# A change to a kernel

A Trainium2 kernel in raw Bass. Each change is traced through the code before it is run; then its result is given, and at the end why.

## The inputs

From the reference program:

~~~python
kernel_name = 'mk_seq_postln_d2_jaxref_r4_8a5948'
~~~

The reference program's inputs, by name, type and shape:

~~~text
L0_attn_x: float32 [4, 1024, 256]
L0_attn_Wq: float32 [256, 256]
L0_attn_Wk: float32 [256, 256]
L0_attn_Wv: float32 [256, 512]
L0_attn_Wg: float32 [256, 512]
L0_attn_Wgk1: float32 [256, 16]
L0_attn_Wgk2: float32 [16, 256]
L0_attn_bgk2: float32 [256]
L0_attn_Wo: float32 [512, 256]
L0_attn_rms_w: float32 [128]
L0_ffn_ln_gamma: float32 [256]
L0_ffn_ln_beta: float32 [256]
L0_ffn_router_w: float32 [8, 256]
L0_ffn_gate_up_w: float32 [8, 1536, 256]
L0_ffn_down_w: float32 [8, 256, 768]
L0_ffn_shared_gate_up_w: float32 [512, 256]
L0_ffn_shared_down_w: float32 [256, 256]
L1_attn_Wq: float32 [512, 256]
L1_attn_bq: float32 [512]
L1_attn_Wk: float32 [512, 256]
L1_attn_bk: float32 [512]
L1_attn_Wv: float32 [256, 256]
L1_attn_bv: float32 [256]
L1_attn_Wo: float32 [256, 256]
L1_attn_bo: float32 [256]
L1_attn_head_norm_w: float32 [16, 16]
L1_attn_lq1: float32 [16, 16]
L1_attn_lk1: float32 [16, 16]
L1_attn_lq2: float32 [16, 16]
L1_attn_lk2: float32 [16, 16]
L1_ffn_Wr: float32 [256, 8]
L1_ffn_Wi: float32 [8, 256, 256]
L1_ffn_Wo: float32 [8, 256, 256]
~~~

## The kernel

This version passes the check below. Parts that the changes do not touch are left out, as marked.

~~~python
from collections import namedtuple
from contextlib import ExitStack
import numpy as np
import concourse.bass as bass
from concourse import mybir
F32 = mybir.dt.float32
BF16 = mybir.dt.bfloat16
F32R = mybir.dt.float32r
I32 = mybir.dt.int32
U32 = mybir.dt.uint32
NT = 71
ALU = mybir.AluOpType
# ... lines 13 to 51 left out
    return e.activation(dst, tmp, ACT.Exp, scale=-0.5)
# ... lines 53 to 61 left out
    S = GLA(K.banks[0])
# ... lines 63 to 89 left out
    ST8 = sb("S", [128, 2, 2, 4, 128])
# ... lines 91 to 740 left out
def moe(nc, A, K, PS, D, own, before):
    ctx = ExitStack()
    S = MOE(K.banks[1])
# ... lines 744 to 773 left out
    W = K.W
# ... lines 775 to 1287 left out
    def pe(e):
# ... lines 1289 to 1296 left out
        def turn(t):
# ... lines 1298 to 1313 left out
        turn(AHEAD)
        up(AHEAD)
        turn(AHEAD + 1)
# ... lines 1317 to 1323 left out
        for t in range(AHEAD + 1, 8):
            if t < 7:
                turn(t + 1)
# ... lines 1327 to 1339 left out
            for k in HALF:
                a = e.matmul(PS[:, 6 + i, :], ONE[:], W.squares[i][:, k, :], start=k == 0, stop=k == 1)
            a.then_inc(S.pe_ww, 1)
        def up_place(s):
            return e.value_load(TI[0:1, s:s + 1], min_val=0, max_val=7 * 6144)
        def down_place(s):
            return e.value_load(TI[0:1, 72 + s:73 + s], min_val=0, max_val=7 * 3072)
        def down_rows(s, r):
            b, h, l = 3 * ((s + 1) % 2) + 2, HTH[s % 2], HTL[s % 2]
            if s == 0:
                e.wait_ge(S.m_ld_down, 128)
            if s + 2 >= NT:
                e.wait_ge(S.yo, s - 1)
            o = PS[:, b, 0:256]
            for i in range(6):
                if i in (0, 4):
                    e.wait_ge(S.ht, 2 * s + 1 + i // 4)
                for part in HALF:
                    e.matmul(o, h[:, 128 * i:128 * i + 128], high(r, 1536 * part + 256 * i, 256), start=i + part == 0, stop=False)
            for i in range(6):
                if i in (0, 4):
                    e.wait_ge(S.htl, 2 * s + 1 + i // 4)
                a = e.matmul(o, l[:, 128 * i:128 * i + 128], high(r, 256 * i, 256), start=False, stop=i == 5)
            a.then_inc(S.pe_dn, 1)
        turn_rows(0)
        turn_rows(1)
        down(7)
        e.wait_ge(S.te, 1)
        e.wait_ge(S.m_ld_we, 128)
        first = up_place(0)
        for s in range(NT + 2):
            b0, b1 = 3 * (s % 2), 3 * ((s + 1) % 2)
            if s < NT:
                r = first
                for c in HALF:
                    if s > 1:
                        e.wait_ge(S.htl, 2 * (s - 2) + 1 + c)
                    up_rows(PS[:, b0 + c, :], s, r, c)
                if s == 0:
                    e.wait_ge(S.sxa, 16)
                    up_rows(PS[:, 2, :], 0, r, 2).then_inc(S.pe_up, 1)
            if 0 < s < NT - 1:
                turn_rows(s + 1)
            if s + 1 < NT:
                first = up_place(s + 1)
            if s > 1:
                last = down_place(s - 2)
            if 0 < s < NT:
                if s > 2:
                    e.wait_ge(S.yo, s - 2)
                up_rows(PS[:, b0 + 2, :], s, r, 2).then_inc(S.pe_up, 1)
            if s == NT:
                row_lengths(0)
                row_lengths(1)
                e.wait_ge(S.hh, NT)
                down_rows(s - 2, last)
            if 0 < s <= NT:
                for i in range(6):
                    if i in (0, 4):
                        e.wait_ge(S.hs, 2 * s - 1 + i // 4)
                    a = e.transpose(PS[:, b1 + i // 4, 128 * (i % 4):128 * (i % 4) + 128], HI[:, 128 * i:128 * i + 128], idn[:])
                a.then_inc(S.pe_ht, 1)
            if s > 1 and s != NT:
                down_rows(s - 2, last)
    def done(e):
        e.wait_ge(K.cleared, 1)
        e.wait_ge(S.yo, NT)
        e.wait_ge(S.ww_cs, 3)
        e.wait_ge(y_st[0], nth(NT - 1))
        e.wait_ge(y_st[1], nth(NT - 2))
    side = dict(ahead_loads=ahead_loads, ahead_experts=ahead_experts, turned_x=turned_x, silu=silu, gate_up=gate_up, add_shared=add_shared,
                turn_x=turn_x, shared_up=shared_up, shared_down=shared_down)
    return namedtuple("Stage", "pe dve act pool sp done side")(pe, dve, act, pool, sp, done, namedtuple("Side", side)(**side))
ROPE = group("""r_ld_mrc r_mrc r_ld_v r_x0 r_x1 r_x2 r_x3 r_x4 r_x5 r_x6 r_x7 r_vs0 r_vs1 r_pp0 r_pp1 r_pp2
    r_vhi r_vlo r_mv r_rs r_nm r_xn pe_rx r_xhi r_xlo pe_ab tt r_sum r_hi r_lo r_lop pe_val r_val r_ones""")
F16 = mybir.dt.float16
FIRST = [("moments", 0, i) for i in QUAD] + [("root", 0, 0), ("norm", 0, 0)] + [("moments", 1, i) for i in QUAD] + [("turn", 0, 0), ("root", 1, 0), ("norm", 1, 0)]
on_pool = lambda i: i % 4 == 2
def low_made(S, i):
    made = [on_pool(n) for n in range(i + 1)]
# ... lines 1420 to 1426 stand in the diff
def rope(nc, A, K, PS, D, own, before):
    ctx = ExitStack()
    S = ROPE(K.banks[0])
    sb = lambda n, s, d=F32: ctx.enter_context(nc.sbuf_tensor(n, s, d))
    X = K.X
    XH, XO = sb("XH", [128, 2, 4096], F32R), sb("XO", [128, 2, 4096], F32R)
    NMR = sb("NMR", [128, 4])
    W = K.W
    WWH, WWL, CS = W.high, W.low, W.tables
    WV1, BV = sb("WV1", [128, 2, 256]), sb("BV", [128, 256])
    WVH, WVL = sb("WVH", [128, 2, 256], F32R), sb("WVL", [128, 2, 256], F32R)
    VS = [sb(f"VS{i}", [128, 4, 288]) for i in range(2)]
    BB = sb("BB", [128, 2, 4])
    NP = 3
    TT = [sb(f"TT{i}", [128, 4, 512]) for i in range(NP)]
    PP = [sb(f"PP{i}", [128, 2, 2, 512], F16) for i in range(NP)]
    x_in = D.XR[128:4224, :].rearrange("(p t) d -> p t d", p=128)
    x_ld, vs_st, pp_st = (S.r_x0, S.r_x1, S.r_x2, S.r_x3, S.r_x4, S.r_x5, S.r_x6, S.r_x7), (S.r_vs0, S.r_vs1), (S.r_pp0, S.r_pp1, S.r_pp2)
    nth = lambda t: 16 * (t // 2 + 1)
    place = lambda i: (i // 8, i // 2 % 2, i % 2, i // 4 % 2)
    ctx.close()
    def sp(e, fetch_first):
        leave(e, K, before)
        def residual(g):
            e.dma_start(X[:, 4 * g:4 * g + 4, :], x_in[:, 4 * g:4 * g + 4, :]).then_inc(x_ld[g], 16)
        residual(0)
        for d, n in ((BB, "bqk"), (WV1, "wv1"), (BV, "bv")):
            e.dma_start(d[:], A[n]).then_inc(S.r_ld_v, 16)
        for g in range(1, 8):
            residual(g)
        e.dma_start(K.MRF[:], A["c_mrc"]).then_inc(S.r_ld_mrc, 16)
        def store(i):
            b, qi, c, hf = place(i)
            e.wait_ge(*low_made(S, i))
            e.dma_start(D.PARTS[qi, b, c, :, :, 512 * hf:512 * hf + 512].rearrange("f p s -> p f s"),
                        PP[i % NP][:].rearrange("p a h s -> p (a h) s")).then_inc(pp_st[i % NP], 16)
        for i in range(32):
            if i > 0:
                store(i - 1)
            if i == 12:
                e.wait_ge(K.cleared, 2)
                for z, n in enumerate((3, 3, 2)):
                    e.wait_ge(pp_st[z], 16 * n)
            if 12 <= i < 27:
                fetch_first(e, (i - 12) // 5, (i - 12) % 5)
            if i % 4 == 3:
                b, q = i // 8, i // 4 % 2
                e.wait_ge(S.r_val, i // 2 + 1)
                e.dma_start(D.VP[b][:, 4 * q:4 * q + 4, :], VS[q][:]).then_inc(vs_st[q], 16)
        store(31)
    def pool(e):
        leave(e, K, before)
        clear(e, K, K.banks[1], 2)
        for i in range(32):
            z = TT[i % NP]
            for h, op in ((0, ALU.subtract), (1, ALU.add)):
                e.wait_ge(S.tt, 2 * i + h + 1)
                e.tensor_tensor(z[:, h, :], z[:, h, :], z[:, 2 + h, :], op).then_inc(S.r_sum, 1)
            for what, g, _ in ahead(i, 0):
                if what == "norm":
                    e.wait_ge(S.r_rs, g + 1)
                    e.wait_ge(S.r_xn, g)
                    e.tensor_tensor(NMR[:], K.ST[:, 0:4, 1], K.RS[:, 0:4], ALU.mult).then_inc(S.r_nm, 1)
            if i >= 1 and on_pool(i - 1):
                u = (i - 1) % NP
                e.wait_ge(S.r_hi, i - 1 + 1)
                e.tensor_tensor(PP[u][:, 1, :, :], TT[u][:, 0:2, :], PP[u][:, 0, :, :], ALU.subtract).then_inc(S.r_lop, 1)
    def act(e):
        leave(e, K, before)
        def sums(g, pair):
            e.wait_ge(x_ld[g], 16)
            for j in pair:
                c = 512 * g + 256 * (j % 2)
                n = own.act.on(e.activation(XH[:, j // 2, c:c + 256], X[:, 4 * g + j, :], ACT.Copy, accum_out=K.ST[:, j, 0:1]))
            return n
        def squares(g, pair):
            for j in pair:
                c = 512 * g + 256 * (j % 2)
                n = own.act.on(e.activation(XH[:, j // 2, c:c + 256], X[:, 4 * g + j, :], ACT.Square, bias=K.ST[:, j, 1:2], accum_out=K.ST[:, j, 2:3]))
            return n
        def bring(what, g, i):
            if what == "moments" and g > 1:
                if i < 2:
                    n = sums(g, (2 * i, 2 * i + 1))
                if i == 1:
                    e.wait_ge(own.act.sem, n)
                    n = own.act.on(e.activation(K.ST[:, 0:4, 1], K.ST[:, 0:4, 0], ACT.Copy, scale=-1.0 / 256))
                    e.wait_ge(own.act.sem, n)
                if i > 1:
                    n = squares(g, (2 * i - 4, 2 * i - 3))
                if i == 3:
                    e.wait_ge(own.act.sem, n)
            if what == "norm" and g > 1:
                e.wait_ge(S.r_nm, g - 1)
                for j in QUAD:
                    a = e.activation(X[:, 4 * g + j, :], X[:, 4 * g + j, :], ACT.Identity, bias=NMR[:, j:j + 1], scale=K.RS[:, j:j + 1])
                a.then_inc(S.r_xn, 1)
            if what == "root":
                if g < 2:
                    e.wait_ge(S.r_mv, g + 1)
                    if g == 1:
# ... lines 1528 to 1533 stand in the diff
                for k in HALF:
                    e.wait_ge(S.pe_rx, 2 * g + k + 1)
                    e.activation(XH[:, k, c], PS[:, 6 + k, :], ACT.Copy).then_inc(S.r_xhi, 1)
        def high(i):
            e.wait_ge(S.r_sum, 2 * i + 2)
            if i >= NP:
                e.wait_ge(pp_st[i % NP], 16 * (i // NP))
            e.activation(PP[i % NP][:, 0, :, :], TT[i % NP][:, 0:2, :], ACT.Copy).then_inc(S.r_hi, 1)
        e.preload_act_table_set("natural_log_exp_and_others")
        for what, g, i in FIRST:
            bring(what, g, i)
        e.wait_ge(S.r_ld_v, 48)
        e.activation(WVH[:], WV1[:], ACT.Copy).then_inc(S.r_vhi, 1)
        bring("moments", 2, 0)
        bring("moments", 2, 1)
        for i in range(32):
            for what, g, j in ahead(i, 0):
                bring(what, g, j)
            if i > 0:
                high(i - 1)
            if i == 3:
                e.wait_ge(S.r_ld_mrc, 16)
                e.activation(K.MR[:], K.MRF[:], ACT.Copy).then_inc(S.r_mrc, 1)
        high(31)
    def dve(e):
        leave(e, K, before)
        def bring(what, g, i):
            xs = [X[:, 4 * g + j, :] for j in range(4)]
            if what == "moments" and g < 2:
                e.wait_ge(x_ld[g], 16)
                own.dve.on(e.bn_stats(K.ST[:, i, :], xs[i]))
                if i == 3:
                    e.wait_ge(own.dve.sem, own.dve.n)
                    for j in QUAD:
                        a = e.bn_aggr(K.MV[:, j, :], K.ST[:, j, :])
                    a.then_inc(S.r_mv, 1)
            if what == "norm" and g < 2:
                e.wait_ge(S.r_rs, g + 1)
                xs = [X[:, 4 * g + j, :] for j in QUAD]
                layernorm_apply(e, K, xs, xs)[-1].then_inc(S.r_xn, 1)
            if what == "turn":
                c = slice(512 * g, 512 * g + 512)
                for k in HALF:
                    e.wait_ge(S.r_xhi, 2 * g + k + 1)
                    e.tensor_tensor(XO[:, k, c], PS[:, 6 + k, :], XH[:, k, c].bitcast(F32), ALU.subtract).then_inc(S.r_xlo, 1)
        def low(i):
            e.wait_ge(S.r_hi, i + 1)
            e.tensor_tensor(PP[i % NP][:, 1, :, :], TT[i % NP][:, 0:2, :], PP[i % NP][:, 0, :, :], ALU.subtract).then_inc(S.r_lo, 1)
        for q in HALF:
            e.memset(VS[q][:], 1.0).then_inc(S.r_ones, 1)
        for what, g, i in FIRST:
            bring(what, g, i)
        for i in range(32):
            b, qi, c, hf = place(i)
            ka = 2 * (i % 3)
            for h in HALF:
                for o, f in ((0, h), (1, 1 - h)):
                    e.wait_ge(S.pe_ab, 2 * i + o + 1)
                    if i >= NP:
                        e.wait_ge(S.r_sum, 2 * (i - NP) + h + 1)
                        e.wait_ge(*low_made(S, i - NP))
                    a = e.scalar_tensor_tensor(out=TT[i % NP][:, 2 * o + h, :], in0=PS[:, ka + o, :], scalar=BB[:, qi, 2 * c + o:2 * c + o + 1],
                                               in1=CS[qi][:, f, 512 * hf:512 * hf + 512], op0=ALU.add, op1=ALU.mult)
                a.then_inc(S.tt, 1)
            if i == 1:
                e.wait_ge(S.r_vhi, 1)
                e.tensor_tensor(WVL[:], WV1[:], WVH[:].bitcast(F32), ALU.subtract).then_inc(S.r_vlo, 1)
            if i > 1 and not on_pool(i - 2):
                low(i - 2)
            for what, g, j in ahead(i, 0):
                bring(what, g, j)
            if i % 4 == 3:
                j = i // 4
                for h in HALF:
                    e.wait_ge(S.pe_val, 2 * j + h + 1)
                    if j > 1:
                        e.wait_ge(vs_st[hf], 16 * (j // 2))
                    else:
                        e.wait_ge(S.r_ones, 2)
                    e.tensor_tensor(
                        VS[hf][:, 2 * h:2 * h + 2, 0:272].rearrange("p i (h d) -> p i h d", d=17)[:, :, :, 0:16],
                        PS[:, 6 + h, :].rearrange("p (i h d) -> p i h d", i=2, d=16),
                        BV[:].rearrange("p (h d) -> p h d", d=16).unsqueeze(1).to_broadcast([128, 2, 16, 16]), ALU.add).then_inc(S.r_val, 1)
        low(31)
# ... lines 1618 to 1623 stand in the diff
                    e.wait_ge(S.r_xn, g + 1)
                    if g == 1:
                        e.wait_ge(S.r_xlo, k + 1)
                    elif g > 1:
                        e.wait_ge(S.r_val, 2 * (g - 2) + k + 1)
                    for j in QUAD:
                        a = e.transpose(PS[:, 6 + k, 128 * j:128 * j + 128], X[:, 4 * g + j, 128 * k:128 * k + 128], idn[:])
                    a.then_inc(S.pe_rx, 1)
        for what, g, i in FIRST:
            bring(what, g, i)
        for i in range(32):
            b, qi, c, hf = place(i)
            ts = slice(1024 * b + 512 * hf, 1024 * b + 512 * hf + 512)
            ka = 2 * (i % 3)
            e.wait_ge(S.r_xlo, 2 * (2 * b + hf) + 2)
            for o in HALF:
                if i > 2:
                    e.wait_ge(S.tt, 2 * (i - 2))
                f = slice(256 * c + 128 * o, 256 * c + 128 * o + 128)
                for k in HALF:
                    a = mm3(e, PS[:, ka + o, :], WWH[qi][:, k, f], WWL[qi][:, k, f], XH[:, k, ts], XO[:, k, ts], k == 0, k == 1)
                a.then_inc(S.pe_ab, 1)
            for what, g, j in ahead(i, 2):
                bring(what, g, j)
            if i % 4 == 3:
                j = i // 4
                for h in HALF:
                    e.wait_ge(S.r_vlo, 1)
                    if j < 7:
                        e.wait_ge(S.r_xlo, 2 * (j + 1) + h + 1)
                    else:
                        e.wait_ge(S.r_val, 2 * (j - 1) + h + 1)
                    for n in HALF:
                        t0 = 512 * j + 256 * h + 128 * n
                        for k in HALF:
                            t = slice(t0, t0 + 128)
                            a = mm3(e, PS[:, 6 + h, 256 * n:256 * n + 256], XH[:, k, t], XO[:, k, t], WVH[:, k, :], WVL[:, k, :], k == 0, k == 1)
                    a.then_inc(S.pe_val, 1)
    def done(e):
        e.wait_ge(K.cleared, 2)
        e.wait_ge(S.r_lo, 24)
        e.wait_ge(S.r_lop, 8)
        e.wait_ge(S.r_val, 16)
        for z in range(NP):
            e.wait_ge(pp_st[z], 16 * ((32 - z + NP - 1) // NP))
        for s in vs_st:
            e.wait_ge(s, 64)
    def read(e):
        e.wait_ge(S.tt, 64)
        e.wait_ge(S.r_val, 16)
        e.wait_ge(S.r_mrc, 1)
    return namedtuple("Stage", "pe dve act pool sp done read")(pe, dve, act, pool, sp, done, read)
ATT = group("""a_ld_w a_ld_lq a_qk0 a_qk1 a_qk2 a_qk3 a_row0 a_row1 a_row2 a_row3 a_vp0 a_vp1
    pe_mx mx mxc pe_nm mhi mlow pe_sc ex sel pe_av ot0 ot1 pe_hd ohs rcp nlr hd oa sq1 ms rt osc1 nm4 pe_pj pj pe_op op mv4 rs4 xd
    ones_k lam1 lam2 lamx mtop hnw bo""")
MAXUNIT = 2.0 ** 15
def attention(nc, A, K, PS, D, own, before, keep):
    S = ATT(K.banks[1])
    s4 = lambda n, s, d=F32: keep.enter_context(nc.sbuf_tensor(n, s, d))
    X = K.X
    NE = 4
    WO1 = s4("WO1", [128, 2, 256])
    BO, HN = s4("BO", [128, 256]), s4("HN", [128, 2])
    L1, L2, NL = s4("L1", [128, 16]), s4("L2", [128, 16]), s4("NL", [128, 16])
    NM = [s4(f"NM{i}", [128, 2, 2, 2, 8]) for i in range(2)]
    MP = [s4(f"MP{i}", [32, 2, 128], F16) for i in range(2)]
    MT = s4("MT", [32, 128])
    OT = s4("OT", [128, 1024])
    OA = [s4(f"OA{i}", [128, 8, 256]) for i in range(2)]
    OB = s4("OB", [128, 8, 256])
    RC = s4("RC", [128, 8, 2, 2])
    OH = [s4(f"OH{i}", [128, 8, 2, 2, 17]) for i in range(2)]
    O1, O2 = s4("O1", [128, 8, 2, 16]), s4("O2", [128, 8, 2, 16])
    MS, ML = s4("MS", [128, 128]), s4("ML", [128, 128])
    with nc.sbuf_tensor("ZL", [128, 2, 4096], F32R) as ZL:
        pass
    QS, KS = [[K.QK[:, 2 * i + j] for i in range(3)] + [s4(f"{n}S3", [128, 2, 1024], F16)[:]] for j, n in enumerate("QK")]
    VP = [s4(f"VP{i}", [128, 8, 288]) for i in range(2)]
    s4("GAP", [128, 1536])
    CH, CL = s4("CH", [128, 2, 8, 256], F32R), s4("CL", [128, 2, 8, 256], F32R)
# ... lines 1704 to 1776 left out
    def turn(key, sem, value, bank=None):
# ... lines 1778 to 1781 left out
    for w, s, c, k in steps():
        b = w // 8 - 1
        if c == "m" and unit_at(w, k):
            v, u = unit_at(w, k)
            turn(("max", v, u), S.mx, NU * v + u + 1)
        if c == "r" and -1 <= w < 31:
            turn(("rows", w + 1), S.mhi, w + 2)
        if c == "h" and w >= 1:
            turn(("heads", w - 1), S.ohs, w)
# ... lines 1791 to 1793 left out
        if c == "end":
# ... lines 1795 to 1798 left out
            if s in joins.get(w, ()):
                turn(("matrix", joins[w][s]), M.clo, 2 * joins[w][s] + 2)
    turn(("heads", 31), S.ohs, 32, 0)
    for k in HALF:
        turn(("join", k), S.pj, 13 + k, 0)
    for q in HALF:
        turn(("out", q), S.op, 13 + q, 0)
# ... lines 1806 to 2273 left out
    S, T = at.M, at.S
# ... lines 2275 to 2517 left out
        PS = ctx.enter_context(nc.psum_tensor("PS", [128, 8, 512], F32))
# ... lines 2519 to 2522 left out
        small.update(NALL=sb("NALL", [128, 32, 256], F32, room))
        room.close()
        small.update(W=turned_weights(lambda n, s, d: sb(n, s, d, room)))
        room.close()
        small.update(E=sb("E", [128, 4, 4, 512], F32, room))
        room.close()
        small.update(ZH=sb("ZH", [128, 2, 4096], F32R))
        small.update(LGA=sb("LGA", [128, 32, 8], F32, first), X=None, QK=None, MRF=None, MR=None,
                     WSS=sb("WSS", [128, 24], F32, first), WSC=sb("WSC", [128, 24], F32, first), GBN=sb("GBN", [128, 2], F32, first),
                     banks=[[ctx.enter_context(nc.semaphore(f"s{i}_{j}")) for j in range(n)] for i, n in enumerate((64, 60, 22))],
                     left=ctx.enter_context(nc.semaphore("left")), cleared=ctx.enter_context(nc.semaphore("cleared")),
                     gathered=[ctx.enter_context(nc.semaphore(f"gathered{i}")) for i in range(3)], added=[ctx.enter_context(nc.semaphore(f"added{i}")) for i in range(2)])
# ... lines 2535 to 2650 left out
~~~

## The check

Each version is built for the chip and then run in the instruction-level simulator with its race detector on. The run must end, and the outputs must be finite and agree with the reference within bounds. A version can fail by a data race, a semaphore race, a deadlock, NaN or inf, wrong values, a read of memory that it has not written, or a refusal by the build. The simulator fills memory that was never written with NaN and refuses most reads of bytes that still belong to an earlier tile. The race detector takes semaphore waits and drains, with what follows from them, as order. Queue order serves between TensorE's matmuls and transposes, except in the row-tile case below; on another engine it does not order a compute instruction's write after an earlier compute instruction's read, whatever the distance. It also counts as data races, when nothing orders them, two engines on one PSUM bank and 32-partition quadrant, reads included; two matmuls from different row tiles of one tiling mode into one bank and quadrant; and two Pool instructions in which different Q7 cores both read or both write the same 16 partitions, the cores being counted from each operand's start partition. A wait on an engine's compute instruction covers its earlier compute instructions. Most reads of SBUF or PSUM bytes last written under another tensor's name are refused, padding included.

## Change 1, to the kernel above

~~~diff
--- before.py
+++ after.py
@@ -1420,7 +1420,7 @@
     return (S.r_lop, made.count(True)) if on_pool(i) else (S.r_lo, made.count(False))
 def ahead(i, place):
     g, k = (i + 1) // 4 + 2, (i + 1) % 4
-    todo = [("turn", i // 4 + 1, 0)] if i % 4 == place and i < 28 else []
+    todo = [("turn", i // 4 + 1, 0)] if i == 1 or (i % 4 == place and 4 <= i < 28) else []
     if g < 8:
         todo += ([("moments", g, 0), ("moments", g, 1)], [("moments", g, 2), ("moments", g, 3), ("root", g, 0)], [("norm", g, 0)], [])[k]
     return todo
@@ -1528,6 +1528,8 @@
                         e.wait_ge(S.r_xn, 1)
                     rsqrt(e, own.act, K, K.RS[:, 0:4], K.MV[:, 0:4, 1], K.LV[:, 0:4], 1.0, 0).then_inc(S.r_rs, 1)
                 else:
+                    if g == 2:
+                        e.wait_ge(S.r_xn, 2)
                     rsqrt(e, own.act, K, K.RS[:, 0:4], K.ST[:, 0:4, 2], K.LV[:, 0:4], 1.0 / 256, 0).then_inc(S.r_rs, 1)
             if what == "turn":
                 c = slice(512 * g, 512 * g + 512)
@@ -1618,6 +1620,10 @@
     def pe(e):
         leave(e, K, before)
         idn = K.IDN
+        def keep_busy():
+            for n in range(13):
+                e.matmul(PS[:, 5, :], WWH[0][:, 0, 0:128], WWH[0][:, 0, :], start=True, stop=True)
+        keep_busy()
         def bring(what, g, i):
             if what == "turn":
                 for k in HALF:
~~~

### Trace

1. The hunks in order.
 - `ahead`: the "turn" of group 1 now comes at i == 1 for every caller. It was at i = 0 for place 0 (ACT, DVE, Pool) and i = 2 for place 2 (PE). Later turns keep their trips. It touches banks 6 and 7, XH, XO, `pe_rx`, `r_xhi`, `r_xlo`.
 - ACT root: for g == 2, `e.wait_ge(S.r_xn, 2)` is added before `rsqrt` writes K.RS.
 - PE: `keep_busy` issues 13 matmuls from WWH[0] into bank 5, after `leave`, with no semaphore.

2. Is any turn lost or doubled? At i = 1, i // 4 + 1 = 1. Place 0 then gives i = 4..24, groups 2..7; place 2 gives i = 6..26, groups 2..7. Group 0 stays in FIRST. Each group comes once, on all engines.

3. Could the move deadlock the first trips?
 - PE: i = 0 and i = 1 matmuls need `r_xlo` >= 2, from FIRST's turn 0. Then turn 1 needs `r_xn` >= 2 and `r_xlo` >= 1, 2, and raises `pe_rx` to 3, 4.
 - ACT: i = 0 has moments 2 and root 2, which needs `r_xn` 2 from DVE's norm 1; that needs `r_rs` 2, already issued by ACT. At i = 1, turn 1 needs `pe_rx` 3, 4, then norm 2 needs `r_nm` 1.
 - Pool: i = 1 needs `tt` 4, then `r_rs` 3 (root 2) and `r_xn` 2, and gives `r_nm` 1.
 - DVE: i = 1 products need `pe_ab` 3, 4, before PE's turn 1; then its turn needs `r_xhi` 3, 4.
 ACT's `high(0)` follows norm 2, and DVE's `low(0)` comes at i = 2. PE's i = 3 needs `tt` >= 2 and its values need `r_xlo` 3, 4, given at DVE's i = 1. At i = 4 PE needs `r_xlo` 4. No circle appears.

4. Are banks 6 and 7 safe? Turn 1 waits `r_xlo` >= k + 1, so DVE has read turn 0's bank, and that followed ACT's `r_xhi`. Value matmuls at i = 3 wait `r_xlo` >= 3 + h. Turn 2 at i = 6 waits `r_val` >= 1, 2. ACT and DVE readings remain chained by `r_xhi`.

5. Root 2 used to stand behind ACT's turn 1, whose `pe_rx` >= 3 implied `r_xn` >= 2. Is K.RS overwritten while DVE's norm 1 reads it? The added wait closes that: `layernorm_apply(...)[-1].then_inc(S.r_xn, 1)`. Squares of group 2 also run earlier, writing ST column 2 and XH columns 1024..1535. ST's last DVE readers are the `bn_aggr` calls, covered by `r_mv` >= 2 in root 1. XH group 2 is not read before turn 2. K.LV's earlier Exp reading is covered by the own.act waits in moments.

6. Can different increments meet the `r_xn` waits? DVE makes 1 and 2. ACT makes 3 only after `r_nm` 1, and Pool makes that after waiting `r_xn` >= 2. ACT's new wait precedes its own increment. Order is fixed.

7. `keep_busy` operands. WWH is used as stationary and moving F32R data; slices reach 256 + 128 + 128 = 512, so `WWH[0][:, 0, :]` should be 512 wide against the 512 fp32 of bank 5. One bank and a 128-wide stationary fit the limits in the Trainium skill's PSUM and TensorE pages. The declaration of W is left out.

8. Is WWH written before this read? It was formerly first read after `r_xlo` >= 2. Now only `leave(e, K, before)` stands in front, and its body is left out. The rope stage shows no load of WWH and no explicit wait for it on any engine, so the ordering lies in the preceding stage's end. The printed `done` of moe waits `yo` NT, `ww_cs` 3 and the stores. PE itself handled squares of these weights in `row_lengths`. Nothing printed leaves WWH open.

9. Does bank 5 still have a reader? The last moe use is `down_rows(70)`: b = 3 * (71 % 2) + 2 = 5. Its reader finishes with `yo` 71, which `done` awaits. The transposes at s = 71 go to banks 0 and 1. In rope the next use is i = 2, ka = 4, o = 1: PE again, full-height matmuls with start set. DVE reads bank 5 only after `pe_ab` 6. The filler is overwritten and never read.

10. Weighing: the move is closed by `r_xlo`, `r_xhi` and the new `r_xn` wait. The riskiest access is `keep_busy`'s early reading of WWH and writing of bank 5, which rests on `leave` with moe's `e.wait_ge(S.yo, NT)` and `e.wait_ge(S.ww_cs, 3)`. The remaining doubt is whether those cover WWH's writer for PE; if not, a data race would be met first. A pass is forecast.

Verdict before the run: it passes the check (chance of passing: 83 in 100).

### Result

The version passed the check. It also gave the right result on a Trainium2 chip.

## Why change 1 passed

A near version failed with a data race:

~~~text
RaceCondition: Single-core race (core 0)
WRITE(RS) without proper synchronization with prior op READ(RS) which is DVE instruction #1618, but this WRITE is only synchronized with DVE instructions through #1615.
Prior Instruction I-13436 : DVE TensorScalarPtr wait:S[s0_19]>=2 out=[dt.float32@X_set+1024:[[8192, 128], [1, 256]]] in=[dt.float32@X_set+1024:[[8192, 128], [1, 256]], dt.float32@MV_set:[[8, 128], [1, 1]], dt.float32@RS_set:[[4, 128], [1, 1]]] op0=AluOpType.subtract reverse0=False op1=AluOpType.mult reverse1=False apply_transpose=False is_tensor_scalar_addr=False is_scalar_tensor_tensor=False is_tensor_tensor_scan=False negate_second_output=False 
[cut]
~~~

From that version to this one:

~~~diff
--- before.py
+++ after.py
@@ -1529,4 +1529,6 @@
                     rsqrt(e, own.act, K, K.RS[:, 0:4], K.MV[:, 0:4, 1], K.LV[:, 0:4], 1.0, 0).then_inc(S.r_rs, 1)
                 else:
+                    if g == 2:
+                        e.wait_ge(S.r_xn, 2)
                     rsqrt(e, own.act, K, K.RS[:, 0:4], K.ST[:, 0:4, 2], K.LV[:, 0:4], 1.0 / 256, 0).then_inc(S.r_rs, 1)
             if what == "turn":
~~~

Moving group 1's turn from i = 0 to i = 1 for ACT removes an indirect guard. ACT's i = 0 list used to start with that turn, whose `e.wait_ge(S.pe_rx, 2 * g + k + 1)` needed 3. PE gives 3 only after its own `e.wait_ge(S.r_xn, g + 1)`, which needs 2. So the root of group 2 could not overwrite K.RS before DVE's norm of group 1 had finished.

After the move, the root at i = 0 comes first. The added `e.wait_ge(S.r_xn, 2)` restores that order directly.

The near version lacks only this wait. Its message names a WRITE of RS against a DVE `TensorScalarPtr` that waits `S[s0_19]>=2`. Counting the names in ROPE from 0 makes s0_19 `r_rs`, and offset 1024 in X is row block 4, the first of group 1. That is `layernorm_apply` in norm 1. ACT's earlier wait `r_mv` >= 2 covers DVE's work only through the `bn_aggr` calls of group 1.

The deciding rule comes from the check's text and the message: a write on one engine after a read on another needs a semaphore chain. In this version every named chain is present.

The trace in hindsight. The forecast was right. Step 5 decided it: it found that the old `pe_rx` >= 3 implied `r_xn` >= 2, and that the new wait replaces it. The near run confirms this. Steps 8 and 9 rested on the left-out body of `leave` and on the left-out code of the stage before, so the early read of WWH and the write of bank 5 were only argued as likely ordered. Step 5's remark on K.LV also leans on the left-out body of `rsqrt`. The pass settles these for the simulator, and the correct result on the chip agrees for that run.

To carry over. When a step is moved later in an engine's program, list the waits that it gave to the instructions behind it, including those implied through another engine. Check that each shared buffer overwritten there, such as the K.RS statistics, still has a wait on its last reader.
